# A change to a kernel

A Trainium2 kernel in raw Bass. Each change is traced through the code before it is run; then its result is given, and at the end why.

## The inputs

From the reference program:

~~~python
kernel_name = 'mk_macaron_d1_jaxref_r8_1e8380'
~~~

The reference program's inputs, by name, type and shape:

~~~text
L0_attn_x: float32 [32, 256, 128]
L0_attn_in_w1: float32 [512, 128]
L0_attn_conv_w1: float32 [256, 1, 4]
L0_attn_conv_b1: float32 [256]
L0_attn_xp_w1: float32 [40, 256]
L0_attn_dtp_w1: float32 [256, 8]
L0_attn_dtp_b1: float32 [256]
L0_attn_A_log1: float32 [256, 16]
L0_attn_Dvec1: float32 [256]
L0_attn_out_w1: float32 [128, 256]
L0_attn_in_w2: float32 [512, 128]
L0_attn_conv_w2: float32 [256, 1, 4]
L0_attn_conv_b2: float32 [256]
L0_attn_xp_w2: float32 [40, 256]
L0_attn_dtp_w2: float32 [256, 8]
L0_attn_dtp_b2: float32 [256]
L0_attn_A_log2: float32 [256, 16]
L0_attn_Dvec2: float32 [256]
L0_attn_out_w2: float32 [128, 256]
L0_ffn_gate_w: float32 [8, 128]
L0_ffn_wg: float32 [8, 512, 128]
L0_ffn_wu: float32 [8, 512, 128]
L0_ffn_wd: float32 [8, 128, 512]
~~~

## The kernel

This version passes the check below. Parts that the changes do not touch are left out, as marked.

~~~python
from contextlib import ExitStack
import concourse.bass as bass
from concourse import mybir
ACT = mybir.ActivationFunctionType
ALU = mybir.AluOpType
AX = mybir.AxisListType
F32 = mybir.dt.float32
F32R = mybir.dt.float32r
BF16 = mybir.dt.bfloat16
I32 = mybir.dt.int32
U32 = mybir.dt.uint32
NE = 8
TAPS = 4
# ... lines 14 to 23 stand in the diff
LNEXP = "natural_log_exp_and_others"
def put(heap, item):
    heap.append(item)
    i = len(heap) - 1
    while i and heap[(i - 1) // 2][:2] > item[:2]:
# ... lines 29 to 31 left out
def least(heap):
    top, item = heap[0], heap.pop()
    if heap:
        i, n = 0, len(heap)
        while 2 * i + 1 < n:
# ... lines 37 to 45 left out
class Op:
    def __init__(self, engs, fn, after, behind, ns, pri, table, takes, dma, name, size):
        self.engs, self.fn, self.after, self.behind = engs, fn, after, behind
        self.ns, self.pri, self.table, self.takes = ns, pri, table, takes
        self.dma, self.name = dma, name
        self.size = size
        self.eng = self.value = self.sem = self.seen = self.start = self.end = None
# ... lines 53 to 58 left out
        self.i, self.free, self.last = i, free, []
class Ring:
    def __init__(self, n):
        self.n, self.k, self.slots = n, 0, [[] for _ in range(n)]
    def take(self):
        i = self.k % self.n
        self.k += 1
        s = Slot(i, self.slots[i])
        self.slots[i] = s.last
        return s
class Bank:
    def __init__(self):
        self.bank, self.last, self.open = None, [], 0
# ... lines 72 to 77 left out
class Plan:
# ... lines 79 to 85 left out
    def op(self, eng, fn, after=(), behind=(), ns=200.0, pri=0.0, table=None, takes=None, dma=None, name="", size=0.0):
        engs = (eng,) if isinstance(eng, str) else tuple(eng)
        o = Op(engs, fn, list(after), list(behind), ns, pri, table, takes, dma, name, size)
        self.ops.append(o)
        return o
    def order(self):
# ... lines 92 to 107 left out
        free = {e: 0.0 for e in self.ENGS}
        bank = [(0.0, b, []) for b in self.banks]
# ... lines 110 to 120 left out
        while left:
# ... lines 122 to 205 left out
            for d, wait in o.next:
                d.left -= 1
                d.ready = max(d.ready, o.end + self.LINK.get((e, d.engs[0]), 150.0) if wait else o.end)
# ... lines 209 to 218 left out
    def emit(self, block):
# ... lines 220 to 224 left out
        for o in self.done:
            know = seen[o.eng]
            waits = {}
            for d in sorted(o.after, key=lambda d: -d.end):
                if know.get(d.sem, 0) >= d.value:
                    continue
                waits[d.sem] = max(waits.get(d.sem, 0), d.value)
# ... lines 232 to 235 left out
            if o.dma is not None:
                o.sem, step = o.dma, 16
            elif o.signals:
                o.sem, step = o.eng, 1
            else:
                step = 0
            if step:
                count[o.sem] = count.get(o.sem, 0) + step
                o.value = count[o.sem]
                o.seen = dict(know)
                o.seen[o.sem] = o.value
            queues[o.eng].append((o, waits, step))
        def play(e):
            def run(eng):
                table = None
                for o, waits, step in queues[e]:
                    if e == "act" and o.table not in (None, table):
                        table = o.table
                        eng.preload_act_table_set(table)
                    for s, v in waits.items():
                        eng.wait_ge(self.sems[s], v)
                    ins = o.fn(eng)
                    if DEBUG and ins is not None:
                        o.last_name = ins.ins.name if hasattr(ins, "ins") else ins.name
                    if step:
                        ins.then_inc(self.sems[o.sem], step)
            return run
# ... lines 263 to 266 left out
        block.sync(play("sp"))
def macaron(nc, x, cst, wT, gw, mw, rw, out, F1, F2, U=30.0):
    NB = x.shape[0]
    NT = 2 * NB
    f_ntile = lambda nb: (512 * nb + NE * 127) // 128
# ... lines 272 to 287 left out
    used = [0]
    def sb(name, shape, dt=F32):
        n = 1
        for s in shape[1:]:
# ... lines 292 to 300 stand in the diff
    DG = sb("dg", [128, 2, 2, 128])
    OW = sb("ow", [128, 2, 2, 128])
    AN = sb("an", [128, 2, 2, NS])
    VEC = sb("vec", [128, 2, 2, 2])
    GT = sb("gt", [128, NE])
    ID = sb("id", [128, 128])
# ... lines 307 to 332 stand in the diff
    XS = sb("xs", [128, 2, 2, 128])
    GG = sb("gg", [128, 3, 2, 128])
    RT = sb("rt", [128, 256])
    XR = sb("xr", [128, 2, 2, 128])
    ST = sb("st", [128, 4, 2, 6])
    MV = sb("mv", [128, 4, 2, 2])
    RS = sb("rs", [128, 4, 2, 2])
    LG = sb("lg", [128, 2, 2, NE])
# ... lines 341 to 343 left out
    OH = sb("oh", [128, 1, NE, 16], BF16)
# ... lines 345 to 348 left out
    CAR = sb("car", [128, NC, 5, NE])
    CI = sb("ci", [128, NC, NE], I32)
    NI = 16 * max((b + 3) // 4 for b in F1 + F2)
    IDX = sb("idx", [128, 2, NI])
    RK = sb("rk", [128, 2, NI])
    SLI = sb("sli", [128, 2 * NT], I32)
    PC = sb("pc", [128, NT, 2])
    EI = sb("ei", [1, NX], I32)
    PS = [ctx.enter_context(nc.psum_tensor(f"ps{i}", [128, 512], F32)) for i in (0,)]
    PSB = [ctx.enter_context(nc.psum_tensor(f"psb{i}", [128, 4, 256], F32)) for i in range(2)]
    PSP = [ctx.enter_context(nc.psum_tensor(f"psp{i}", [128, 512], F32)) for i in range(3)]
# ... lines 360 to 365 stand in the diff
    of = out.rearrange("b l d -> (b l) d")
    rows = lambda ap, r, k: ap[128 * r:128 * (r + k), :].rearrange("(k p) d -> p k d", p=128)
    sems = {}
    def sem(name):
        if name not in sems:
            sems[name] = ctx.enter_context(nc.semaphore("s_" + name))
        return name
    for e in Plan.ENGS:
        sem(e)
    P = Plan(sems, list(range(3)), stick=TUNE["stick"])
    op = P.op
# ... lines 377 to 385 stand in the diff
        def tail(self, i=None):
            return self.past[-self.n:]
    def dma(eng_ap_out, eng_ap_in):
        return lambda e: e.dma_start(eng_ap_out, eng_ap_in)
    C0 = Stream("c", 6)
    load = lambda dst, src, after=(), pri=-99.0, size=131072.0: C0.dma(dma(dst, src), after, pri, size)
    stage = [DA[:, :, :, :].rearrange("p a b c -> p (a b c)"), H[:, :, :, :].rearrange("p a b c -> p (a b c)")]
    l_id = load(ID[:, :], cst["ident"])
    l_gt = load(GT[:, :], gw)
# ... lines 395 to 419 stand in the diff
    l_vec = load(VEC[:, :, :, :], mw["vec"], pri=-87)
    l_al = load(AN[:, :, :, :], mw["al"], pri=-87)
    pw = -40.0
    a_exp = op("act", lambda e: e.activation(AN[:, :, :, :], AN[:, :, :, :], ACT.Exp), [l_al], pri=pw, table=LNEXP)
    a_neg = op("dve", lambda e: e.tensor_scalar(AN[:, :, :, :], AN[:, :, :, :], -1.0, None, op0=ALU.mult), [a_exp], pri=pw)
    c_dg = [op("dve", lambda e, d=d, h=h: e.tensor_scalar(DG[:, d, h, :], ID[:, :], VEC[:, d, h, 1:2], None, op0=ALU.mult),
               [l_id, l_vec], pri=pw) for d in range(2) for h in range(2)]
    mfree = [c_tri, c_sel, c_ce, c_mk]
    s_in = stage[1][:, 0:512].rearrange("p (a b) -> p a b", a=2)
# ... lines 429 to 436 stand in the diff
    z_lo = op("dve", lambda e: e.tensor_tensor(ZW[1][:, :, :], s_zw, ZW[0][:, :, :].bitcast(F32), ALU.subtract), [z_hi], pri=pw, ns=602)
    s_dt = XR[:, 0:2, :, :].rearrange("p a b c -> p (a b c)")
    s_dh = YT[:, 0, :]
    dt_done = []
    l_dt = load(s_dt.rearrange("p (a b) -> p a b", a=2), mw["dt"], pri=-85)
    prev = []
    for d in range(2):
        src, dst = s_dt[:, 256 * d:256 * (d + 1)], DTW[:, d, :]
        a = op("act", lambda e, src=src, dst=dst: e.activation(dst, src, ACT.Copy), [l_dt], pri=pw, ns=300)
        b = op("dve", lambda e, src=src, dst=dst: e.tensor_tensor(s_dh, src, dst.bitcast(F32), ALU.subtract), [a, prev], pri=pw)
        b2 = op("dve", lambda e: e.tensor_scalar(s_dh, s_dh, PM[:, 1:2], None, op0=ALU.mult), [b, l_pm], pri=pw)
        c = op("dve", lambda e, dst=dst: e.scalar_tensor_tensor(dst, dst.bitcast(F32), PM[:, 0:1], s_dh, ALU.mult, ALU.add), [b2], pri=pw)
# ... lines 449 to 466 stand in the diff
        fill(c, -97 if c == 0 else -60 + c)
    zero_all = Z0.tail()
    r_ln, r_xn = [Ring(2), Ring(2)], [Ring(1), Ring(NXN - 1)]
    def norm(src, after, pri, r=1):
        s, q = r_xn[r].take(), r_ln[r].take()
        s.i, q.i = s.i + r, q.i + 2 * r
        a = op("dve", lambda e: [e.bn_stats(ST[:, q.i, k, :], src[:, k, :]) for k in range(2)][-1], [after, q.free], pri=pri, ns=400)
        b = op("dve", lambda e: [e.bn_aggr(MV[:, q.i, k, :], ST[:, q.i, k, :]) for k in range(2)][-1], [a], pri=pri, ns=150)
        c = op("pool", lambda e: e.tensor_scalar(RS[:, q.i, :, 0:1], MV[:, q.i, :, 1:2], 1e-5, None, op0=ALU.add), [b, q.free], pri=pri, ns=185)
        d = op("pool", lambda e: e.tensor_tensor(RS[:, q.i, :, 1:2], RS[:, q.i, :, 0:1], PM[:, 2:4].unsqueeze(2), ALU.pow), [c, l_pm], pri=pri, ns=628)
        f = op("dve", lambda e: [e.tensor_scalar(XN[:, s.i, k, :], src[:, k, :], MV[:, q.i, k, 0:1], RS[:, q.i, k, 1:2],
                                                 op0=ALU.subtract, op1=ALU.mult) for k in range(2)][-1], [d, s.free], pri=pri, ns=512)
        q.last += [f]
        return s, f
    r_rt, r_lg, r_oh = Ring(1), Ring(2), Ring(1)
    r_idx, r_dv = [Ring(1), Ring(1)], [Ring(1), Ring(1)]
    r_pt, r_inc = Ring(1), Ring(1)
    st_xn = Stream("sxn", 3)
    class Route:
        def __init__(self, f, c, t0, nb, ci):
            self.f, self.c, self.t0, self.nb, self.ci = f, c, t0, nb, ci
            self.area = area_of[f, c]
            self.col0 = sum(areas[:self.area])
            self.idx = r_idx[f].take()
# ... lines 491 to 496 left out
            self.may_scatter, self.scattered = [], []
        def add(self, b, s, f, pri):
            XNs = XN[:, s.i, :, :]
            gb = self.t0 // 2 + b
            self.xn_stored[b] = st_xn.dma(dma(rows(XND, 2 * gb, 2), XNs), [f, xn_free.get(gb)], pri)
            blk = min(4, self.nb - (b // 4) * 4)
            if b % 4 == 0:
                self.dv, self.idxs, self.dvs = r_dv[self.f].take(), [], []
            lg, j0, f_ = r_lg.take(), 2 * (b % 4), self.f
            g, w = Bank(), r_rt.take()
            t = op("pe", lambda e: [e.matmul(PSP[g.bank][:, 128 * k:128 * (k + 1)], XNs[:, k, :], ID[:, :], is_transpose=True,
                                             start=True, stop=True) for k in range(2)][-1], [f, l_id, w.free, lg.free], takes=g, pri=pri, ns=230, name="rT")
# ... lines 509 to 526 left out
        def rank(self, b0, nb, pri):
            f, ci, ix, dv = self.f, self.ci, self.f, self.dv
            nt, S, c0 = 2 * nb, 16, 4 * b0
# ... lines 530 to 570 left out
        def place(self, pri):
            f, ci, ix, S, cur = self.f, self.ci, self.f, 4 * self.nb, self.cur
            N, PD, EN, BS = CAR[:, ci, cur, :], CAR[:, ci, 2, :], CAR[:, ci, 3, :], CAR[:, ci, 4, :]
# ... lines 574 to 576 left out
            d = op("dve", lambda e: e.tensor_tensor_scan(EN, ONE[:, 0:NE], PD, 0.0, ALU.mult, ALU.add), [c, c_one], pri=pri, ns=80)
            g = op("dve", lambda e: e.tensor_tensor(BS, EN, PD, ALU.subtract), [d], pri=pri, ns=80)
            w = r_inc.take()
            src, last = RK[:, ix, 0:S], [self.idx_w, w.free]
            for k in range(NE):
                t, dst = RA[:, 0:S], INC[:, 64 * (k % 2):64 * (k % 2) + S]
                h = op("dve", lambda e, k=k, t=t: e.tensor_scalar(t, IDX[:, ix, 0:S], float(k), BS[:, k:k + 1], op0=ALU.is_equal, op1=ALU.mult),
                       [g, last], pri=pri, ns=120)
                h2 = op("dve", lambda e, src=src, dst=dst, t=t: e.tensor_tensor(dst, src, t, ALU.add), [h], pri=pri, ns=120)
                src, last = dst, [h2]
            self.slots = op("dve", lambda e, src=src: e.tensor_copy(SLI[:, 2 * self.t0:2 * self.t0 + S], src),
                            [last, [combined.get(self.t0 // 2 + k) for k in range(self.nb)] if f else []], pri=pri, ns=100)
            self.idx.last += [self.slots]
            w.last += [self.slots]
            ej = r_inc.take()
            nj = self.nj
            jv = JV[:, 0:nj]
            src, last = None, [ej.free, l_jv, d]
            for k in range(NE):
                dst = (INC, RA)[k % 2][0:1, 0:nj]
                if k == 0:
                    fn = lambda e, dst=dst: e.tensor_scalar(dst, jv, EN[0:1, 0:1], None, op0=ALU.is_ge)
                else:
                    fn = lambda e, k=k, src=src, dst=dst: e.scalar_tensor_tensor(dst, jv, EN[0:1, k:k + 1], src, ALU.is_ge, ALU.add)
                h = op("dve", fn, [last], pri=pri, ns=120)
                src, last = dst, [h]
            self.eid = op("dve", lambda e: e.tensor_scalar(EI[:, self.col0:self.col0 + nj], src, 7.0, None, op0=ALU.min), [last, self.may_scatter], pri=pri, ns=100)
            ej.last += [self.eid]
    def copy(e, dst, src):
        return e.activation(dst, src, ACT.Copy) if e.engine == mybir.EngineType.Activation else e.tensor_copy(dst, src)
    r_xs = Ring(2)
    ld_xs = Stream("lxs", 2)
    xn_free = {}
    def scatter(R, b, p):
        s = r_xs.take()
        gb = R.t0 // 2 + b
        ld = ld_xs.dma(dma(XS[:, s.i, :, :], rows(XND, 2 * gb, 2)), [R.xn_stored[b], s.free, R.slots], p)
        xn_free[gb] = ld
        last = []
        for k in range(2):
            for j in range(2):
# ... lines 618 to 627 stand in the diff
    stored = {(f, c): [] for f in range(2) for c in range(len((F1, F2)[f]))}
    class Experts:
        def __init__(self, R):
            self.R, self.stored = R, stored[R.f, R.c]
        def tile(self, j, pri, mode):
            R = self.R
            T0, nj, YD = R.col0, R.nj, YSD[R.f, R.c]
            if j % 2 == 0:
                self.xl = r_xl.take()
                k = min(2, nj - j)
                self.ld = ld_xl.dma(dma(XL[:, self.xl.i, 0:k, :], rows(XSD[R.area], j, k)), [R.scattered, zero[R.area], self.xl.free], pri - 1.0)
                self.yo = r_yo.take()
# ... lines 640 to 647 stand in the diff
                while len(regs) < NREG:
                    regs.append(e.alloc_register(f"expert{len(regs)}"))
                i = e.matmul(PSP[g.bank][:, 0:128], src, ID[:, :], is_transpose=True, start=True, stop=True)
                e.reg_load(regs[rg.i], ecol)
# ... lines 652 to 674 stand in the diff
                mode.opens.append(c0)
# ... lines 676 to 698 stand in the diff
            self.ys.append(w)
            if j % 2 == 1 or j == nj - 1:
                k = j % 2 + 1
                o = st_yo.dma(dma(rows(YD, j + 1 - k, k), YO[:, yo.i, 0:k, :]), [self.ys], pri)
                yo.last += [o]
                self.stored.append(o)
        @property
# ... lines 706 to 712 stand in the diff
    ld_x = Stream("lx", NXI)
    def gather(R, b, E, dst, free, srcd, xafter, pri):
        x_s = r_xi.take()
        gb = R.t0 // 2 + b
# ... lines 717 to 719 left out
        ld = ld_x.dma(dma(XI[:, x_s.i, :, :], rows(srcd, 2 * gb, 2)), [xafter, x_s.free], pri)
        got = []
        for k in range(2):
            s = r_g.take()
            gs = []
            for j in range(2):
                col = 2 * (R.t0 + 2 * b + k) + j
                gs.append(op("pool", lambda e, s=s, j=j, col=col: e.indirect_dma_start(
                    out=GG[:, s.i, j, :], out_offset=None, in_=YSD[R.f, R.c], in_offset=bass.IndirectOffsetOnAxis(ap=SLI[:, col:col + 1], axis=0)),
                    [E.ready, R.slots, s.free], ns=1038, pri=pri, dma=sem(f"ga{s.i}"), size=65536.0))
            t = R.t0 + 2 * b + k
            a = op("dve", lambda e, s=s, t=t, k=k: e.scalar_tensor_tensor(
                XI[:, x_s.i, k, :], GG[:, s.i, 0, :], PC[:, t, 0:1], XI[:, x_s.i, k, :], ALU.mult, ALU.add), [gs, ld, R.pc_w], pri=pri, ns=260)
            o = op("dve", lambda e, s=s, t=t, k=k: e.scalar_tensor_tensor(
                dst[:, k, :], GG[:, s.i, 1, :], PC[:, t, 1:2], XI[:, x_s.i, k, :], ALU.mult, ALU.add), [a, free], pri=pri, ns=260)
# ... lines 735 to 738 left out
        x_s.last += got
        combined[gb] = got
        return got
    class Window:
# ... lines 743 to 749 stand in the diff
    def mamba(u, d, xn, xn_w, xr, xr_w):
        W = windows[u]
        f0 = U * (u - TUNE["f0"])
        g, xt = Bank(), r_xt.take()
        per = FL if d else ID
        def trans(e):
            for k in range(2):
# ... lines 757 to 776 stand in the diff
                     [u0, l_vec], behind=[W.opens], pri=W.pri - U, ns=400, table=SILU) for h in range(2)]
        else:
            u0 = None
            uw = [op("act", lambda e, h=h: e.activation(Uu[:, h, :], PSP[g1.bank][:, 256 * h:256 * (h + 1)], ACT.Silu, bias=VEC[:, d, h, 0:1]),
                     [m1, us.free, l_vec], behind=[W.opens], pri=W.pri - U, ns=350, table=SILU) for h in range(2)]
        g1.last += [u0] if u0 else uw
        g2, sz = Bank(), r_sz.take()
# ... lines 784 to 790 stand in the diff
        if TUNE["copyz"]:
            z0 = op(("act", "dve"), lambda e: copy(e, szv, PSP[g2.bank][:, :]), [m2, sz.free], pri=f0, ns=480)
            zw = op("act", lambda e: e.activation(szv, szv, ACT.Silu), [z0], behind=[W.opens], pri=W.pri - U, ns=520, table=SILU)
        else:
            z0 = None
            zw = op("act", lambda e: e.activation(szv, PSP[g2.bank][:, :], ACT.Silu),
                    [m2, sz.free], behind=[W.opens], pri=W.pri - U, ns=480, table=SILU)
        g2.last += [z0 or zw]
        xt.last += [m1, m2]
        W.ops += uw + [zw]
        W.opens += [u0 or m1, z0 or m2]
        fp = U * (u - TUNE["fp"])
        g3, ss = Bank(), r_ss.take()
        S = SS[ss.i]
        def xdbl(e):
            for h in range(2):
# ... lines 807 to 815 stand in the diff
        tmp = DU[:, du.i, :, :].rearrange("p a b -> p (a b)")
        dlv = DL[:, dl.i, :, :].rearrange("p a b -> p (a b)")
        e1 = op("act", lambda e: e.activation(tmp, PSP[g4.bank][:, :], ACT.Abs), [m4, du.free], pri=fp, ns=480)
        e2 = op("act", lambda e: e.activation(tmp, tmp, ACT.Exp, scale=-1.0), [e1], pri=fp, ns=520, table=LNEXP)
        e3 = op("act", lambda e: e.activation(tmp, tmp, ACT.Ln, bias=1.0), [e2], pri=fp, ns=520, table=LNEXP)
        e4 = op("dve", lambda e: e.scalar_tensor_tensor(dlv, PSP[g4.bank][:, :], 0.0, tmp, ALU.max, ALU.add), [e3, dl.free], pri=fp, ns=663)
        g4.last += [e4]
        e5 = op("pool", lambda e: e.tensor_tensor(tmp, dlv, Uu[:, :, :].rearrange("p a b -> p (a b)"), ALU.mult), [e4], pri=fp, ns=1225)
        yb = r_y.take()
        m5 = op("pe", lambda e: [e.matmul(PY[:, 256 * k + 128 * h:256 * k + 128 * (h + 1)], Uu[:, h, 128 * k:128 * (k + 1)], DG[:, d, h, :],
                                          start=k == 0 and h == 0, stop=False, skip_group_check=True) for k in range(2) for h in range(2)][-1],
                [uw, c_dg, yb.free], pri=U * u, ns=900)
        us.last += [m3, e5, m5]
        exps, sums, bw, cw, dls, dus = [], [], [], [], [], []
# ... lines 830 to 847 stand in the diff
                                                              start=True, stop=True) for j in range(4)][-1], [s2, c_sel, bscan[0]], pri=pq[0] - TUNE["bc"] * U, ns=440)
            bw.append(mb)
            gate = [mb, e5, bscan[1]]
            mls = []
            for hf, dst in ((0, oth), (1, raw)):
                ml = op("dve", lambda e, raw=raw, dst=dst, hf=hf: e.tensor_tensor(
                    dst[:, :, :], raw[:, :, :], DU[:, du.i, hf, :].unsqueeze(1).to_broadcast([128, 4, 256]), ALU.mult), gate + mls, pri=pq[0] + (0.01 * hf - TUNE["ml"]) * U, ns=1135)
                mls.append(ml)
            dus.append(mls)
            bscan[:] = []
            for hf, src in ((0, oth), (1, raw)):
                da, hs = r_da.take(), r_h.take()
                p = pq[hf]
                ex = [op("act", lambda e, da=da, j=j, hf=hf, n0=n0: e.activation(
                    DA[:, da.i, j, 1:256], DL[:, dl.i, hf, 1:256], ACT.Exp, scale=AN[:, d, hf, n0 + j:n0 + j + 1]),
                    [e4, da.free, a_neg, z_da], pri=p - TUNE["ex"] * U, ns=400, table=LNEXP) for j in range(4)]
                exps.append(ex)
                sc = op("dve", lambda e, src=src, da=da, hs=hs: e.tensor_tensor_scan(
                    H[:, hs.i, :, :].rearrange("p a b -> p (a b)"), DA[:, da.i, :, :].rearrange("p a b -> p (a b)"),
                    src[:, :, :].rearrange("p a b -> p (a b)"), 0.0, ALU.mult, ALU.add), [mls[hf], ex, hs.free], pri=p - TUNE["ml"] * U, ns=1135)
                da.last += [sc]
                bscan.append(sc)
                hc = op("pool", lambda e, hs=hs, cb=cb: e.tensor_tensor(H[:, hs.i, :, :], H[:, hs.i, :, :], CB[:, cb.i, :, :], ALU.mult),
                        [sc, cw], pri=p, ns=2303)
                cb.last.append(hc)
                yt = op("pe", lambda e, hs=hs, hf=hf, end=n0 == NS - 4: [e.matmul(
                    PY[:, 256 * k + 128 * hf:256 * k + 128 * (hf + 1)], H[:, hs.i, j, 128 * k:128 * (k + 1)], ID[:, :], is_transpose=True,
                    start=False, stop=end, skip_group_check=True) for k in range(2) for j in range(4)][-1], [hc], behind=[m5], pri=p - TUNE["yt"] * U, ns=870)
                hs.last += [yt]
                sums.append(yt)
                dls.append(ex)
        ss.last += bw + [m4]
        dl.last += [dls, e5]
        du.last += [dus]
        pe_ = U * (u + 1 - TUNE["pe"])
        sy = SZ[:, sz.i, :, :]
        yg = op("dve", lambda e: e.tensor_tensor(sy.rearrange("p a b -> p (a b)"), PY[:, :], sy.rearrange("p a b -> p (a b)"), ALU.mult),
                [sums, m5, zw], pri=pe_, ns=602)
        yb.last += [yg]
        g6, yts = Bank(), r_yt.take()
        t6 = op("pe", lambda e: [e.matmul(PSP[g6.bank][:, 256 * h + 128 * k:256 * h + 128 * (k + 1)], sy[:, k, 128 * h:128 * (h + 1)], ID[:, :],
                                          is_transpose=True, start=True, stop=True) for h in range(2) for k in range(2)][-1], [yg, yts.free], takes=g6, pri=pe_, ns=440, name="yT")
# ... lines 890 to 906 left out
    R = {(f, c): None for f in range(2) for c in range(len(chunks[f]))}
    E = {}
    st_x2, st_o = Stream("sx2", 3), Stream("so", 2)
# ... lines 910 to 918 left out
    def ffn1_add(c, b, pri):
        r = chunk(0, c)
        s = r_xi.take()
        ld = ld_x.dma(dma(XI[:, s.i, :, :], rows(xf, r.t0 + 2 * b, 2)), [s.free], pri - 3)
# ... lines 923 to 936 left out
    ahead = min(len(F1), 1 + TUNE["ahead"])
# ... lines 938 to 958 left out
    for c in range(1, len(F1)):
        lo, hi = opens[c], 2 * beg1[c] - 2
# ... lines 961 to 994 left out
    def window_tiles(w):
        W, n = windows[w], len(fill[w])
        for i, (f, c, j) in enumerate(fill[w]):
            E[f, c].tile(j, W.pri - U * TUNE["g0"] + U * TUNE["g1"] * (i + 0.5) / n, W)
    for w in range(2 * NB):
        at(w - 1.5, window_tiles, w)
    box = {}
    def front(b, pri):
        c = max(c for c in range(len(F1)) if beg1[c] <= b)
        xr = r_xr.take()
        XRv = XR[:, xr.i, :, :]
        got = gather(R[0, c], b - beg1[c], E[0, c], XRv, [xr.free, dt_done], xf, [], pri)
# ... lines 1007 to 1013 left out
    def after(b, pri):
# ... lines 1015 to 1017 left out
        x2_st[b] = st_x2.dma(dma(rows(X2D, 2 * b, 2), XRv), w7, pri)
# ... lines 1019 to 1021 left out
    for b in range(NB):
        at(2 * b - TUNE["pg"], front, b, U * (2 * b - TUNE["pg"]))
        at(2 * b - 0.9, unit, b, 0)
        at(2 * b + 0.1, unit, b, 1)
        at(2 * b + 2.05, after, b, U * (2 * b + 2 + TUNE["af"]))
    c = len(F2) - 1
    end = 2 * NB
    for b in range(F2[c]):
        at(end + 2.1, lambda b: scatter(R[1, c], b, U * end + 5), b)
    for i, (k, j) in enumerate(rest):
        at(end + 2.2, lambda k, j, i: E[1, k].tile(j, U * end - 30 + 0.1 * i, None), k, j, i)
    for j in range(nt2[c]):
        at(end + 2.3, lambda j: E[1, c].tile(j, U * end + 10 + j, None), j)
    for b in range(F2[c]):
# ... lines 1036 to 1042 stand in the diff
        DEBUG.append(P)
        if "plan" in DEBUG:
            return
    with nc.Block() as block:
        P.emit(block)
    ctx.close()
DEBUG = []
def host_arrays(inputs):
    import numpy as np
    g = lambda n: np.asarray(inputs[n], dtype=np.float32)
    a = {}
    a["x"] = np.ascontiguousarray(g("L0_attn_x"))
    wg, wu, wd = g("L0_ffn_wg"), g("L0_ffn_wu"), g("L0_ffn_wd")
    a["w_gu"] = np.ascontiguousarray(np.stack([wg, wu], 1).transpose(3, 0, 1, 2))
    a["w_wd"] = np.ascontiguousarray(wd.reshape(NE, 128, 4, 128).transpose(3, 0, 2, 1))
    a["w_gt"] = np.ascontiguousarray(g("L0_ffn_gate_w").T)
    inx, inz, cw, xp, dt, ow, vec, al = [], [], [], [], [], [], [], []
    for s in "12":
        w = g("L0_attn_in_w" + s)
        inx.append(w[:256].T)
        inz.append(w[256:].T)
# ... lines 1064 to 1077 stand in the diff
        al.append(g("L0_attn_A_log" + s).reshape(2, 128, NS).transpose(1, 0, 2))
    for n, v in (("inx", inx), ("inz", inz), ("cw", cw), ("xp", xp), ("dt", dt), ("ow", ow), ("vec", vec), ("al", al)):
        a["m_" + n] = np.ascontiguousarray(np.stack(v, 1))
    f = np.float32
    a["c_ident"] = np.eye(128, dtype=f)
# ... lines 1083 to 1092 stand in the diff
    cc.append(m.reshape(128, NE * 16))
# ... lines 1094 to 1101 stand in the diff
def program(nc, aps, out, F1, F2, **kw):
    pick = lambda p: {k[2:]: v for k, v in aps.items() if k.startswith(p)}
    w = pick("w_")
    macaron(nc, aps["x"], pick("c_"), w, w["gt"], pick("m_"), None, out, F1, F2, **kw)
CH1 = [4, 4, 8, 16]
CH2 = [16, 8, 4, 4]
def kernel(**inputs):
# ... lines 1109 to 1112 left out
    aps = {n: nc.dram_tensor(f"in_{n}", a.shape, F32, kind="ExternalInput").ap() for n, a in arrays.items()}
    out = nc.dram_tensor("out_0_dram", arrays["x"].shape, F32, kind="ExternalOutput").ap()
# ... lines 1115 to 1117 left out
~~~

## The check

Each version is built for the chip and then run in the instruction-level simulator with its race detector on. The run must end, and the outputs must be finite and agree with the reference within bounds. A version can fail by a data race, a semaphore race, a deadlock, NaN or inf, wrong values, a read of memory that it has not written, or a refusal by the build. The simulator fills memory that was never written with NaN and refuses most reads of bytes that still belong to an earlier tile.

## Change 1, to the kernel above

~~~diff
--- before.py
+++ after.py
@@ -14,10 +14,12 @@
 NS = 16
 NQ = 8
 WINQ = 4
-NPARK = 6
+NPARK = 8
 NREG = 8
+NGW = 3
+NCB = 4
 TUNE = dict(f0=0.9, early=1, fp=0.5, up0=0.45, up1=0.075, g0=1.0, g1=0.9, stick=2.0, copyz=1,
-            bc=0.15, cv=0.1, ex=0.1, yt=0.1, ml=0.0, pe=0.0, pg=1.6, ahead=2, split=0.45, cap1=5, cap2=5, rate=9.0, outs=0.8, af=0.2)
+            bc=0.15, gw=0.2, cv=0.1, ex=0.1, yt=0.1, ml=0.0, pe=0.0, pg=1.6, ahead=2, split=0.45, cap1=5, cap2=5, rate=9.0, outs=0.8, af=0.2)
 NXI = 4
 NXN = 3
 SILU = "silu_and_others"
@@ -292,9 +294,9 @@
             n *= s
         used[0] += n * (2 if dt == BF16 else 4)
         return ctx.enter_context(nc.sbuf_tensor(name, shape, dt))
-    GU = [sb(f"gu{i}", [128, NE, 512], F32R) for i in range(4)]
+    GW = [sb(f"gw{i}", [128, NGW, 512]) for i in range(2)]
     WD = sb("wd", [128, NE, 4, 128])
-    WC = sb("wc", [128, 2, TAPS, 256])
+    WC = [sb(f"wc{i}", [128, 2, TAPS, 256], F32R) for i in range(2)]
     ZW = [sb(f"zw{i}", [128, 2, 256], F32R) for i in range(2)]
     XPW = sb("xpw", [128, 2, 2, 128])
     DTW = sb("dtw", [128, 2, 256], F32R)
@@ -307,26 +309,26 @@
     FL = sb("fl", [128, 128])
     TRI = sb("tri", [128, 128], BF16)
     ONE = sb("one", [128, 128], BF16)
-    SEL = sb("sel", [128, 32], F32R)
+    SEL = sb("sel", [128, 16], F32R)
     CE = sb("ce", [128, NE, 16], BF16)
     MK = sb("mk", [128, 128], BF16)
     JV = sb("jv", [1, 80])
     PM = sb("pm", [128, 4])
     DA = sb("da", [128, 4, 4, 256])
     H = sb("h", [128, 3, 4, 256])
-    CB = sb("cb", [128, 2, 4, 256])
+    CB = sb("cb", [128, NCB, 4, 256])
+    CS = sb("cs", [128, 2, 256])
+    ZR = sb("zr", [128, 8, 128])
     Uu = sb("u", [128, 2, 256])
     DL = sb("dl", [128, 2, 2, 256])
     DU = sb("du", [128, 2, 2, 256])
     SZ = sb("sz", [128, 2, 2, 256])
     SS = [sb(f"ss{i}", [128, 256], F32R) for i in range(2)]
-    XT = sb("xt", [128, 260])
-    XH = [sb("xth", [128, 256], F32R), sb("xtl", [128, 256], F32R)]
+    XH = [sb("xth", [128, 260], F32R), sb("xtl", [128, 260], F32R)]
     YT = sb("yt", [128, 2, 256])
     PG = sb("pg", [128, NPARK, 512])
-    PX = [sb("pxh", [128, NPARK, 128], F32R), sb("pxl", [128, NPARK, 128], F32R)]
+    PX = sb("px", [128, NPARK, 128])
     XL = sb("xl", [128, 2, 2, 128])
-    HT = sb("ht", [128, 2, 4, 128])
     YO = sb("yo", [128, 2, 2, 128])
     XI = sb("xi", [128, NXI, 2, 128])
     XN = sb("xn", [128, NXN, 2, 128])
@@ -360,6 +362,7 @@
     PY = PS[0]
     dr = lambda name, rows: nc.dram_tensor(name, (rows, 128), F32, kind="Internal").ap()
     XND, X2D = dr("xn_d", 256 * NB), dr("x2_d", 256 * NB)
+    CD = nc.dram_tensor("c_d", (2 * NB, 16, 256), F32, kind="Internal").ap()
     XSD = [dr(f"xs{i}_d", 128 * n) for i, n in enumerate(areas)]
     YSD = {(f, c): dr(f"ys{f}_{c}_d", 128 * n) for f in range(2) for c, n in enumerate((nt1, nt2)[f])}
     xf = x.rearrange("b l d -> (b l) d")
@@ -377,9 +380,9 @@
     class Stream:
         def __init__(self, name, n):
             self.name, self.n, self.k, self.past = name, n, 0, []
-        def dma(self, fn, after=(), pri=0.0, size=131072.0):
+        def dma(self, fn, after=(), pri=0.0, size=131072.0, ns=475.0):
             d = self.past[-self.n] if len(self.past) >= self.n else None
-            o = op("sp", fn, [after, d], ns=475.0, pri=pri, dma=sem(f"{self.name}{self.k % self.n}"), name=self.name, size=size)
+            o = op("sp", fn, [after, d], ns=ns, pri=pri, dma=sem(f"{self.name}{self.k % self.n}"), name=self.name, size=size)
             self.past.append(o)
             self.k += 1
             return o
@@ -395,25 +398,12 @@
     l_fl = load(FL[:, :], cst["flip"])
     l_jv = load(JV[:, :], cst["jv"])
     l_pm = load(PM[:, :], cst["pm"])
-    k_cc = load(stage[1][:, 0:416], cst["cc"])
+    k_cc = load(stage[1][:, 0:400], cst["cc"])
     cc = lambda dst, a, b: op("pool", lambda e: e.tensor_copy(dst, stage[1][:, a:b]), [k_cc], pri=-98)
-    c_tri, c_sel = cc(TRI[:, :], 0, 128), cc(SEL[:, :], 128, 160)
-    c_ce, c_mk = cc(CE[:, :, :].rearrange("p a b -> p (a b)"), 160, 288), cc(MK[:, :], 288, 416)
+    c_tri, c_sel = cc(TRI[:, :], 0, 128), cc(SEL[:, :], 128, 144)
+    c_ce, c_mk = cc(CE[:, :, :].rearrange("p a b -> p (a b)"), 144, 272), cc(MK[:, :], 272, 400)
     c_one = op("pool", lambda e: e.memset(ONE[:, :], 1.0), pri=-99)
-    z_src = op("pool", lambda e: e.memset(CB[:, :, :, :], 0.0), pri=-99, ns=2000)
-    gstage = Ring(4)
-    gu_done = {}
-    for i in range(NE):
-        s = gstage.take()
-        st = stage[0][:, 1024 * s.i:1024 * (s.i + 1)]
-        ld = load(st.rearrange("p (a b) -> p a b", a=2), wT["gu"][:, i, :, :], [s.free], pri=-95, size=524288.0)
-        for g in range(2):
-            src = st[:, 512 * g:512 * (g + 1)]
-            hi = op("act", lambda e, src=src, g=g, i=i: e.activation(GU[2 * g][:, i, :], src, ACT.Copy), [ld], pri=-90 + i, ns=520)
-            lo = op("dve", lambda e, src=src, g=g, i=i: e.tensor_tensor(
-                GU[2 * g + 1][:, i, :], src, GU[2 * g][:, i, :].bitcast(F32), ALU.subtract), [hi], pri=-90 + i, ns=602)
-            gu_done[i, g] = lo
-            s.last += [hi, lo]
+    z_src = op("pool", lambda e: e.memset(ZR[:, :, :], 0.0), pri=-99, ns=900)
     l_wd = load(WD[:, :, :, :], wT["wd"], pri=-88, size=2097152.0)
     l_xp = load(XPW[:, :, :, :], mw["xp"], pri=-87)
     l_ow = load(OW[:, :, :, :], mw["ow"], pri=-87)
@@ -429,8 +419,15 @@
     l_in = load(s_in, mw["inx"], [mfree], pri=-86)
     s_cw = stage[1][:, 512:2560].rearrange("p (a b c) -> p a b c", a=2, b=TAPS)
     l_cw = load(s_cw, mw["cw"], [mfree], pri=-86)
-    c_wc = [op("pool", lambda e, d=d, k=k: e.tensor_tensor(WC[:, d, k, :], s_in[:, d, :], s_cw[:, d, k, :], ALU.mult),
-               [l_in, l_cw], pri=pw, ns=700) for d in range(2) for k in range(TAPS)]
+    c_wc = []
+    for d in range(2):
+        s_wc = stage[0][:, 1024 * d:1024 * (d + 1)].rearrange("p (a b) -> p a b", a=TAPS)
+        p = [op("pool", lambda e, d=d, k=k, s_wc=s_wc: e.tensor_tensor(s_wc[:, k, :], s_in[:, d, :], s_cw[:, d, k, :], ALU.mult),
+                [l_in, l_cw], pri=pw, ns=700) for k in range(TAPS)]
+        hi = op("act", lambda e, d=d, s_wc=s_wc: e.activation(WC[0][:, d, :, :], s_wc, ACT.Copy), [p], pri=pw, ns=940)
+        lo = op("dve", lambda e, d=d, s_wc=s_wc: e.tensor_tensor(WC[1][:, d, :, :], s_wc, WC[0][:, d, :, :].bitcast(F32), ALU.subtract),
+                [hi], pri=pw, ns=1135)
+        c_wc += [hi, lo]
     s_zw = stage[1][:, 2560:3072].rearrange("p (a b) -> p a b", a=2)
     l_zw = load(s_zw, mw["inz"], pri=-86)
     z_hi = op("act", lambda e: e.activation(ZW[0][:, :, :], s_zw, ACT.Copy), [l_zw], pri=pw, ns=520)
@@ -449,18 +446,17 @@
         prev = [c]
         dt_done.append(c)
     o_s = [op("dve", lambda e, i=i: e.memset(SS[i][96:128, :].bitcast(F32), 1.0), pri=pw) for i in range(2)]
-    z_xt = op("dve", lambda e: e.memset(XT[:, 0:3], 0.0), pri=pw)
-    stage_done = [gu_done[i, g] for i in range(NE) for g in range(2)] + c_wc + [z_hi, z_lo]
+    z_xt = [op("dve", lambda e, i=i: e.memset(XH[i][:, 0:3].bitcast(F32), 0.0), pri=pw) for i in range(2)]
+    stage_done = c_wc + [z_hi, z_lo]
     z_da = op("dve", lambda e: e.memset(DA[:, :, :, 0:1], 0.0), [stage_done], pri=pw)
     Z0 = Stream("z", 4)
-    zs = CB[:, :, :, :].rearrange("p a b c -> p (a b c)").rearrange("p (k d) -> p k d", d=128)
     zero = {}
     def fill(c, pri):
         r0, r1 = 0, areas[c]
         o = []
         while r0 < r1:
-            k = min(16, r1 - r0)
-            o.append(Z0.dma(dma(rows(XSD[c], r0, k), zs[:, 0:k, :]), [z_src], pri, 65536.0 * k))
+            k = min(8, r1 - r0)
+            o.append(Z0.dma(dma(rows(XSD[c], r0, k), ZR[:, 0:k, :]), [z_src], pri, 65536.0 * k))
             r0 += k
         zero[c] = Z0.tail()
     for c in range(len(areas)):
@@ -618,10 +614,12 @@
                 col = 2 * (R.t0 + 2 * b + k) + j
                 last.append(op("pool", lambda e, k=k, col=col: e.indirect_dma_start(
                     out=XSD[R.area], out_offset=bass.IndirectOffsetOnAxis(ap=SLI[:, col:col + 1], axis=0), in_=XS[:, s.i, k, :], in_offset=None),
-                    [ld, R.slots, R.may_scatter], ns=1038, pri=p, dma=sem(f"sc{s.i}"), size=65536.0))
+                    [ld, R.slots, R.may_scatter, zero[R.area]], ns=1038, pri=p, dma=sem(f"sc{s.i}"), size=65536.0))
         s.last += last
         R.scattered += last[-1:]
-    r_xl, r_pk, r_ht, r_yo = Ring(2), Ring(NPARK), Ring(2), Ring(2)
+    r_xl, r_pk, r_yo = Ring(2), Ring(NPARK), Ring(2)
+    r_gw, ld_gw = [Ring(NGW), Ring(NGW)], [Stream("lg", NGW), Stream("lu", NGW)]
+    spregs = []
     r_reg = Ring(NREG)
     regs = []
     ld_xl, st_yo = Stream("lxl", 2), Stream("syo", 2)
@@ -640,8 +638,7 @@
                 self.ys = []
             xl, yo, s = self.xl, self.yo, r_pk.take()
             g = Bank()
-            h, l = PX[0][:, s.i, :], PX[1][:, s.i, :]
-            gate, src = PG[:, s.i, :], XL[:, xl.i, j % 2, :]
+            x, gate, src = PX[:, s.i, :], PG[:, s.i, :], XL[:, xl.i, j % 2, :]
             ecol = EI[0:1, T0 + j:T0 + j + 1]
             rg = r_reg.take()
             def first(e):
@@ -652,23 +649,32 @@
                 return i
             t = op("pe", first, [self.ld, l_id, s.free, R.eid, rg.free], takes=g, pri=pri, ns=110, name="xT")
             xl.last += [t]
-            a = op("act", lambda e: e.activation(h, PSP[g.bank][:, 0:128], ACT.Copy), [t, s.free], pri=pri, ns=160)
-            b = op("dve", lambda e: e.tensor_tensor(l, PSP[g.bank][:, 0:128], h.bitcast(F32), ALU.subtract), [a, s.free], pri=pri, ns=200)
-            g.last += [b]
-            def three(bank, w):
+            a = op(("act", "dve"), lambda e: copy(e, x, PSP[g.bank][:, 0:128]), [t, s.free], pri=pri, ns=160)
+            g.last += [a]
+            def weights(n, pri):
+                w = r_gw[n].take()
                 def run(e):
-                    r = e.snap(regs[rg.i], min_val=0, max_val=NE - 1)
-                    for n, (p, q) in enumerate(((h, w), (h, w + 1), (l, w))):
-                        i = e.matmul(PSP[bank.bank][:, :], p, GU[q][:, bass.ds(r, 1), :], start=n == 0, stop=n == 2)
+                    while len(spregs) < 2:
+                        spregs.append(e.alloc_register(f"row{len(spregs)}"))
+                    e.reg_load(spregs[n], ecol)
+                    r = e.snap(spregs[n], min_val=0, max_val=NE - 1)
+                    return e.dma_start(GW[n][:, w.i, :].unsqueeze(1), wT["gu"][:, bass.ds(r, 1), n, :])
+                return w, ld_gw[n].dma(run, [R.eid, w.free], pri, 262144.0, 870.0)
+            def product(bank, n, w):
+                def run(e):
+                    for k in range(4):
+                        i = e.matmul(PSP[bank.bank][:, 128 * k:128 * (k + 1)], GW[n][:, w.i, 128 * k:128 * (k + 1)], x, start=True, stop=True)
                     return i
                 return run
             g2 = Bank()
-            m = op("pe", three(g2, 0), [a, b, R.eid, gu_all], takes=g2, pri=pri, ns=700, name="gate")
+            w0, l0 = weights(0, pri - TUNE["gw"] * U)
+            m = op("pe", product(g2, 0, w0), [a, l0], takes=g2, pri=pri, ns=870, name="gate")
+            w0.last += [m]
             if mode is None:
                 c = op("act", lambda e: e.activation(gate, PSP[g2.bank][:, :], ACT.Silu), [m, s.free], pri=pri, ns=480, table=SILU)
                 g2.last += [c]
             else:
-                c0 = op("act", lambda e: e.activation(gate, PSP[g2.bank][:, :], ACT.Copy), [m, s.free], pri=pri, ns=480)
+                c0 = op(("act", "dve"), lambda e: copy(e, gate, PSP[g2.bank][:, :]), [m, s.free], pri=pri, ns=480)
                 g2.last += [c0]
                 c = op("act", lambda e: e.activation(gate, gate, ACT.Silu), [c0], behind=[mode.opens], pri=mode.pri - U, ns=520, table=SILU)
                 mode.ops.append(c)
@@ -676,23 +682,19 @@
                 pri = mode.pri + (TUNE["up0"] + mode.n * TUNE["up1"]) * U
                 mode.n += 1
             g3 = Bank()
-            m2 = op("pe", three(g3, 2), [a, b, R.eid, gu_all], behind=[c], takes=g3, pri=pri, ns=700, name="up")
+            w1, l1 = weights(1, pri - TUNE["gw"] * U)
+            m2 = op("pe", product(g3, 1, w1), [a, l1], behind=[c], takes=g3, pri=pri, ns=870, name="up")
+            w1.last += [m2]
             d = op("dve", lambda e: e.tensor_tensor(gate, PSP[g3.bank][:, :], gate, ALU.mult), [c, m2], pri=pri, ns=602)
             g3.last += [d]
-            g4, ht = Bank(), r_ht.take()
-            t2 = op("pe", lambda e: [e.matmul(PSP[g4.bank][:, 128 * k:128 * (k + 1)], gate[:, 128 * k:128 * (k + 1)], ID[:, :],
-                                              is_transpose=True, start=True, stop=True) for k in range(4)][-1], [d, ht.free], takes=g4, pri=pri, ns=440, name="hT")
-            s.last += [t2]
-            v = op(("act", "dve"), lambda e: copy(e, HT[:, ht.i, :, :].rearrange("p a b -> p (a b)"), PSP[g4.bank][:, :]), [t2, ht.free], pri=pri, ns=480)
-            g4.last += [v]
             g5 = Bank()
             def down(e):
                 r = e.snap(regs[rg.i], min_val=0, max_val=NE - 1)
                 for k in range(4):
-                    i = e.matmul(PSP[g5.bank][:, 0:128], HT[:, ht.i, k, :], WD[:, bass.ds(r, 1), k, :], start=k == 0, stop=k == 3)
+                    i = e.matmul(PSP[g5.bank][:, 0:128], gate[:, 128 * k:128 * (k + 1)], WD[:, bass.ds(r, 1), k, :], start=k == 0, stop=k == 3)
                 return i
-            m3 = op("pe", down, [v, R.eid, l_wd, yo.free], takes=g5, pri=pri, ns=900, name="down")
-            ht.last += [m3]
+            m3 = op("pe", down, [d, R.eid, l_wd, yo.free], takes=g5, pri=pri, ns=870, name="down")
+            s.last += [m3]
             rg.last += [m3]
             w = op(("act", "dve"), lambda e: copy(e, YO[:, yo.i, j % 2, :], PSP[g5.bank][:, 0:128]), [m3, yo.free], pri=pri, ns=160)
             g5.last += [w]
@@ -706,7 +708,6 @@
         def ready(self):
             assert len(self.stored) == (self.R.nj + 1) // 2
             return self.stored[-2:]
-    gu_all = [gu_done[i, g] for i in range(NE) for g in range(2)]
     r_g = Ring(3)
     combined = {}
     r_xi = Ring(NXI)
@@ -743,7 +744,8 @@
         def __init__(self, pri):
             self.pri, self.ops, self.opens, self.n = pri, [], [], 0
     windows = [Window(U * (u - 0.5)) for u in range(2 * NB + 1)]
-    r_da, r_h, r_cb, r_y = Ring(4), Ring(3), Ring(2), Ring(1)
+    r_da, r_h, r_cb, r_y, r_cs = Ring(4), Ring(3), Ring(NCB), Ring(1), Ring(2)
+    st_c, ld_c = Stream("cst", 2), Stream("lc", NCB)
     bpair, bscan = [0], [None, None]
     r_u, r_ss, r_dl, r_du, r_sz, r_xt, r_yt = Ring(1), Ring(2), Ring(2), Ring(2), Ring(2), Ring(1), Ring(1)
     hist = []
@@ -757,20 +759,20 @@
                 i = e.matmul(PSP[g.bank][:, 128 * k:128 * (k + 1)], xn[:, 1 - k if d else k, :], per[:, :], is_transpose=True, start=True, stop=True)
             return i
         t = op("pe", trans, [xn_w, l_id, l_fl, xt.free], takes=g, pri=f0, ns=220, name="mT")
-        x0 = op("act", lambda e: e.activation(XT[:, 3:259], PSP[g.bank][:, 0:256], ACT.Copy), [t, xt.free, z_xt], pri=f0, ns=270)
-        x1 = op("act", lambda e: e.activation(XH[0][:, :], PSP[g.bank][:, 0:256], ACT.Copy), [t, xt.free], pri=f0, ns=270)
-        x2 = op("dve", lambda e: e.tensor_tensor(XH[1][:, :], PSP[g.bank][:, 0:256], XH[0][:, :].bitcast(F32), ALU.subtract), [x1, xt.free], pri=f0, ns=330)
-        g.last += [x0, x2]
+        x1 = op("act", lambda e: e.activation(XH[0][:, 3:259], PSP[g.bank][:, 0:256], ACT.Copy), [t, xt.free], pri=f0, ns=270)
+        x2 = op("dve", lambda e: e.tensor_tensor(XH[1][:, 3:259], PSP[g.bank][:, 0:256], XH[0][:, 3:259].bitcast(F32), ALU.subtract), [x1, xt.free], pri=f0, ns=330)
+        g.last += [x2]
         g1 = Bank()
         def conv(e):
             for h in range(2):
                 for k in range(TAPS):
-                    i = e.matmul(PSP[g1.bank][:, 256 * h:256 * (h + 1)], WC[:, d, k, 128 * h:128 * (h + 1)], XT[:, k:k + 256],
-                                 start=k == 0, stop=k == TAPS - 1)
+                    for n, (a, b) in enumerate(((0, 0), (0, 1), (1, 0))):
+                        i = e.matmul(PSP[g1.bank][:, 256 * h:256 * (h + 1)], WC[a][:, d, k, 128 * h:128 * (h + 1)], XH[b][:, k:k + 256],
+                                     start=k == 0 and n == 0, stop=k == TAPS - 1 and n == 2)
             return i
         early = hist[-1]["exps"][max(TUNE["early"], 0)] if hist else []
         us = r_u.take()
-        m1 = op("pe", conv, [x0, c_wc, us.free], behind=[early if TUNE["early"] >= 0 else None], takes=g1, pri=f0, ns=3450, name="conv")
+        m1 = op("pe", conv, [x1, x2, z_xt, c_wc, us.free], behind=[early if TUNE["early"] >= 0 else None], takes=g1, pri=f0, ns=2600, name="conv")
         if TUNE["copyz"]:
             u0 = op("act", lambda e: e.activation(Uu[:, :, :].rearrange("p a b -> p (a b)"), PSP[g1.bank][:, :], ACT.Copy), [m1, us.free], pri=f0, ns=480)
             uw = [op("act", lambda e, h=h: e.activation(Uu[:, h, :], Uu[:, h, :], ACT.Silu, bias=VEC[:, d, h, 0:1]),
@@ -784,7 +786,7 @@
         def zmm(e):
             for k in range(2):
                 for n, (a, b) in enumerate(((0, 0), (0, 1), (1, 0))):
-                    i = e.matmul(PSP[g2.bank][:, 256 * k:256 * (k + 1)], XH[a][:, 128 * k:128 * (k + 1)], ZW[b][:, d, :], start=n == 0, stop=n == 2)
+                    i = e.matmul(PSP[g2.bank][:, 256 * k:256 * (k + 1)], XH[a][:, 3 + 128 * k:3 + 128 * (k + 1)], ZW[b][:, d, :], start=n == 0, stop=n == 2)
             return i
         m2 = op("pe", zmm, [x1, x2, z_lo, sz.free], behind=[m1], takes=g2, pri=f0, ns=700, name="z")
         szv = SZ[:, sz.i, :, :].rearrange("p a b -> p (a b)")
@@ -807,9 +809,13 @@
                 i = e.matmul(PSP[g3.bank][:, 0:256], XPW[:, d, h, :], Uu[:, h, :], start=h == 0, stop=h == 1)
             return i
         m3 = op("pe", xdbl, [uw, l_xp, ss.free, o_s], takes=g3, pri=fp, ns=870, name="xdbl")
-        s1 = op("act", lambda e: e.activation(S[0:104, :], PSP[g3.bank][0:104, 0:256], ACT.Copy), [m3, ss.free, o_s], pri=fp, ns=270)
-        s2 = op("dve", lambda e: e.tensor_tensor(S[64:104, :], PSP[g3.bank][64:104, 0:256], S[64:104, :].bitcast(F32), ALU.subtract), [s1], pri=fp, ns=340)
-        g3.last += [s2]
+        s1 = op("act", lambda e: e.activation(S[0:96, :], PSP[g3.bank][0:96, 0:256], ACT.Copy), [m3, ss.free, o_s], pri=fp, ns=270)
+        cs = r_cs.take()
+        s3 = op("act", lambda e: copy(e, CS[32:48, cs.i, :], PSP[g3.bank][32:48, 0:256]), [m3, cs.free], pri=fp, ns=270)
+        s2 = op("dve", lambda e: e.tensor_tensor(S[64:88, :], PSP[g3.bank][64:88, 0:256], S[64:88, :].bitcast(F32), ALU.subtract), [s1, s3], pri=fp, ns=340)
+        s4 = st_c.dma(dma(CD[u], CS[32:48, cs.i, :]), [s3], fp, 16384.0)
+        cs.last += [s4]
+        g3.last += [s2, s3]
         g4, dl, du = Bank(), r_dl.take(), r_du.take()
         m4 = op("pe", lambda e: [e.matmul(PSP[g4.bank][:, 256 * h:256 * (h + 1)], DTW[:, d, 128 * h:128 * (h + 1)], S[:, :], start=True, stop=True)
                                  for h in range(2)][-1], [s2, dt_done, du.free, dl.free], takes=g4, pri=fp, ns=230, name="dt")
@@ -830,18 +836,9 @@
         for q4 in range(NS // 4):
             n0 = 4 * q4
             pq = [U * (u + (2 * q4 + 1 + h) / NQ) for h in range(2)]
-            cb, cw = r_cb.take(), []
-            for k in range(2):
-                gc = Bank()
-                mc = op("pe", lambda e, gc=gc, k=k, n0=n0: [e.matmul(
-                    PSP[gc.bank][:, 256 * j:256 * (j + 1)], SEL[:, 16 + n0 + 2 * k + j:17 + n0 + 2 * k + j].to_broadcast([128, 128]), S[:, :],
-                    start=True, stop=True) for j in range(2)][-1], [s2, c_sel, cb.free, zero_all], takes=gc, pri=pq[0] - TUNE["bc"] * U, ns=220, name="C")
-                vc = op("act", lambda e, gc=gc, k=k, cb=cb: e.activation(
-                    CB[:, cb.i, 2 * k:2 * k + 2, :].rearrange("p a b -> p (a b)"), PSP[gc.bank][:, :], ACT.Copy), [mc, cb.free, zero_all],
-                    pri=pq[0] - TUNE["cv"] * U, ns=480)
-                gc.last += [vc]
-                cw.append(vc)
-                ss.last.append(mc)
+            cb = r_cb.take()
+            cw = ld_c.dma(dma(CB[:, cb.i, :, :], CD[u, n0:n0 + 4, :].unsqueeze(0).to_broadcast([128, 4, 256])),
+                          [s4, cb.free], pq[0] - TUNE["cv"] * U, 524288.0)
             raw, oth = PSB[bpair[0] % 2], PSB[(bpair[0] + 1) % 2]
             bpair[0] += 1
             mb = op("pe", lambda e, raw=raw, n0=n0: [e.matmul(raw[:, j, :], SEL[:, n0 + j:n0 + j + 1].to_broadcast([128, 128]), S[:, :],
@@ -1036,7 +1033,7 @@
         at(end + 4, ffn2_out, c, b, U * (end + 2))
     for t, _, fn, args in sorted(agenda, key=lambda a: a[:2]):
         fn(*args)
-    op("sp", lambda e: e.nop(), [st_o.tail(), st_x2.tail(), st_xn.tail(), st_yo.tail(), zero_all, C0.tail()], pri=1e9, name="end")
+    op("sp", lambda e: e.nop(), [st_o.tail(), st_c.tail(), st_x2.tail(), st_xn.tail(), st_yo.tail(), zero_all, C0.tail()], pri=1e9, name="end")
     P.order()
     if DEBUG:
         print("sbuf", used[0], "busy", {k: round(v / 1000, 1) for k, v in P.busy.items()}, "ops", len(P.done))
@@ -1064,14 +1061,14 @@
         cw.append(np.broadcast_to(g("L0_attn_conv_w" + s)[:, 0, :].T[None], (128, TAPS, 256)))
         q = g("L0_attn_xp_w" + s)
         m = np.zeros((128, 256), np.float32)
-        m[0:40] = q
-        m[40:48] = q[0:8]
-        m[64:104] = q
+        m[0:24] = m[64:88] = q[0:24]
+        m[24:32] = q[0:8]
+        m[32:48] = q[24:40]
         xp.append(m.T.reshape(2, 128, 128).transpose(1, 0, 2))
         r = np.zeros((128, 256), np.float32)
         t = g("L0_attn_dtp_w" + s).T
-        r[0:8] = r[40:48] = r[64:72] = t
-        r[104] = r[105] = g("L0_attn_dtp_b" + s)
+        r[0:8] = r[24:32] = r[64:72] = t
+        r[96] = r[97] = g("L0_attn_dtp_b" + s)
         dt.append(r)
         ow.append(g("L0_attn_out_w" + s).T.reshape(2, 128, 128).transpose(1, 0, 2))
         vec.append(np.stack([g("L0_attn_conv_b" + s), g("L0_attn_Dvec" + s)], -1).reshape(2, 128, 2).transpose(1, 0, 2))
@@ -1083,10 +1080,9 @@
     a["c_flip"] = np.ascontiguousarray(np.eye(128, dtype=f)[::-1])
     t = np.arange(128)
     tri = -(t[:, None] >= t[None, :]).astype(f)
-    sel = np.zeros((128, 32), f)
+    sel = np.zeros((128, 16), f)
     for n in range(16):
         sel[8 + n, n] = sel[72 + n, n] = 1
-        sel[24 + n, 16 + n] = sel[88 + n, 16 + n] = 1
     cc = [tri, sel, np.broadcast_to(np.arange(NE, dtype=f)[None, :, None], (128, NE, 16)).reshape(128, -1)]
     m = np.ones((128, NE, 16), f)
     m[:, :, 0] = 0
@@ -1094,8 +1090,8 @@
     a["c_cc"] = np.ascontiguousarray(np.concatenate(cc, 1))
     a["c_jv"] = (128 * np.arange(80, dtype=f))[None]
     pm = np.zeros((128, 4), f)
-    pm[0:8, 0] = pm[64:72, 0] = pm[104, 0] = 1
-    pm[40:48, 1] = pm[105, 1] = 1
+    pm[0:8, 0] = pm[64:72, 0] = pm[96, 0] = 1
+    pm[24:32, 1] = pm[97, 1] = 1
     pm[:, 2:4] = -0.5
     a["c_pm"] = pm
     return a
~~~

### Trace

1. Hunks in order.
 - Constants: NPARK 6 to 8, new NGW=3 and NCB=4.
 - SBUF: GU, XT, HT and the second PX leave. GW, CS, ZR and a hi/lo WC pair arrive. CB goes to 4 slots, XH to 260 columns, SEL to 16.
 - DRAM `CD` [2NB,16,256] is new, and `Stream.dma` gains `ns`.
 - Setup: the constant columns move, the GU staging goes, and zero fills come from ZR. WC is built through stage[0], and `z_xt` clears XH.
 - Scatter also waits on `zero[R.area]`.
 - Experts: weights are fetched by SP through a register, gate/up are produced transposed, and the hT step goes.
 - Mamba: conv uses three fp32r products. C travels PSUM, CS, CD, CB.
 - Host: rows of xp, dt and pm move, and sel narrows to 16 columns.

2. Space. GU frees 4·8·512·4 = 65536 bytes per partition. WC adds 8192, GW 12288, CB 8192, CS 2048, ZR 4096 and PG 4096; XT, HT and PX shrink. The total falls well below the passing one.

3. Constants. `cc` is 128+16+128+128 = 400 columns, matching `stage[1][:, 0:400]` and the cuts 128, 144, 272, 400. `l_in` overwrites columns 0:512 only after `mfree`, which holds all four copies.

4. Does WC staging collide with DA? For d=0 the pool writes stage[0] columns 0:1024, for d=1 1024:2048. `hi` waits `[p]`, `lo` waits `hi`, and both go into `c_wc`. `stage_done = c_wc + [z_hi, z_lo]` gates `z_da`, which gates every `ex`. H, which is stage[1], is first written by `sc`, which waits on `ex`, so the reads of s_in, s_cw and s_zw are over too. Closed.

5. Zero fills. An area of, say, 40 tiles now needs 5 DMAs. `zero[c] = Z0.tail()` names the last four, but the fifth waits on the first through `past[-4]`, so the tail covers all. `[z_src]` orders the memset of ZR before the reads. Scatter waits on the tail, so a zero cannot land over a scattered row.

6. Conv indices. `z_xt` writes columns 0:3 of both XH, `x1`/`x2` write 3:259. Tap k=0 reads 0:256 and k=3 reads 3:259; column 259 is never read. `m1` waits `x1, x2, z_xt, c_wc`. Later windows leave columns 0:3 alone, and `xt.last += [m1, m2]` guards the overwrite. Could h=1's start lose h=0's sum? `first_mm` clears bits over the bank, not data (the Trainium skill's PSUM page), and h=0 has finished its 12 products by then. The three pairs are hi·hi, hi·lo, lo·hi. `zmm` shifts its slices by 3, consistent with the new layout. The odd fp32r start (12 bytes) is a multiple of the element size; the skill's SBUF page asks for no more.

7. xp/dt rows. PSUM rows 0:24 and 64:88 hold dt and B, 24:32 dt again, 32:48 C, the rest zeros from zero columns of XPW. `s1` writes S[0:96]; S[96:128] stays 1.0 from `o_s`. `s2` turns 64:88 into the low part. The dt product is then hi·hi (0:8), hi·lo (24:32, kept as low by pm column 1), lo·hi (64:72), and bias hi/lo on rows 96 and 97. SEL picks 8+n and 72+n, which are B hi and B lo. Are rows 88:96 a stale source? `s1` writes them as zero. Closed.

8. C path. `s3` (ACT, partitions 32:48, legal start) reads g3 after `m3`. Would `s2` on DVE collide with it in the bank? `s2` waits `[s1, s3]`. `g3.last += [s2, s3]` holds the bank. `s4` writes `CD[u]` after `s3`; `cs.last += [s4]` protects the CS slot. The load of CB waits `[s4, cb.free]`. Since a completed semaphore means the data has landed (the skill's DMA page), the DRAM read follows the write. u runs 0 to 2NB-1, n0 is 0, 4, 8, 12, so indices stay inside. `cw` is now one op and `hc` waits `[sc, cw]`; both `hc` enter `cb.last`, so slot 0 is reloaded at the fifth quad only after them. The source broadcasts along partitions, each destination element is named once. CS no longer needs a hi/lo sum because it is plain fp32.

9. Expert weights. `run` is played after the waits, so `reg_load` reads EI after `R.eid`. Each DMA uses `spregs[n]`, overwritten only by a later instruction in the same SP sequencer. Host `w_gu` is [128, NE, 2, 512], so `[:, ds(r,1), n, :]` is [128,1,512], matching `GW[n][:, w.i, :].unsqueeze(1)`. Tile 0 uses slot 0, tile 3 slot 0 again after `w.free` = tile 0's gate or up; the stream's semaphore also has three, with each DMA behind the third previous. No two in flight share one.

10. Arithmetic. GW chunk k as stationary and x [d, token] as moving give [f, token] in columns 128k. The four starts in one bank each complete alone, so nothing is accumulated across them. `down` uses gate chunk k as [f, token] with WD[:, r, k, :] as [f, d], giving [token, d]; host `w_wd` has exactly that order. hT was the transposition now unnecessary. Its waits go with it, and `m3` takes over `d`.

11. Releases. `s.last += [m3]` covers PX (m and m2 precede d, hence m3) and PG. `g.last += [a]`, `g2.last`, `g3.last` and `g5.last` each name the sole reader. `c0` may now sit on DVE, but `c` waits it as data.

12. Can the rings hang? `c` is behind `mode.opens`, which includes later tiles' `c0`. A `c0` of tile j needs `l0(j)`, which needs gate `m(j-3)`, not any Silu. Only up-weight `l1(j)` needs `m2(j-3)`, hence an earlier Silu; no `c0` depends on `l1`. The park ring grows to 8, loosening the only link that closes over Silu. Would SP block `l0` behind `l1`? Queues are filled from `self.done`, which `order()` computes with the dependences; its body is left out, as is bank choice, so this rests on the same mechanism for all streams.

13. End. `st_c.tail()` is awaited; weight and C loads have consumers. Extra semaphores number 2+4+3+3 = 12.

14. Weighing. No step leaves an unordered access, missing writer or wrong index. The riskiest new access is the CB read of CD through DRAM, closed by `[s4, cb.free]`; next is the register-addressed weight load, closed by `[R.eid, w.free]`. The remaining doubt is builder behaviour for SP registers and odd fp32r offsets. The forecast is a pass.

Verdict before the run: it passes the check (chance of passing: 82 in 100).

### Result

The version passed the check.

## Why change 1 passed

A near version read memory that it had not written, or went out of bounds:

~~~text
RuntimeError: Attempt to read data for sbuf tensor ss0 (id: 38) accessed memory that's partially uninitialized
~~~

From that version to this one:

~~~diff
--- before.py
+++ after.py
@@ -746,5 +746,5 @@
     windows = [Window(U * (u - 0.5)) for u in range(2 * NB + 1)]
     r_da, r_h, r_cb, r_y, r_cs = Ring(4), Ring(3), Ring(NCB), Ring(1), Ring(2)
-    st_c, ld_c = Stream("sc", 2), Stream("lc", NCB)
+    st_c, ld_c = Stream("cst", 2), Stream("lc", NCB)
     bpair, bscan = [0], [None, None]
     r_u, r_ss, r_dl, r_du, r_sz, r_xt, r_yt = Ring(1), Ring(2), Ring(2), Ring(2), Ring(2), Ring(1), Ring(1)
@@ -810,5 +810,5 @@
             return i
         m3 = op("pe", xdbl, [uw, l_xp, ss.free, o_s], takes=g3, pri=fp, ns=870, name="xdbl")
-        s1 = op("act", lambda e: e.activation(S[0:88, :], PSP[g3.bank][0:88, 0:256], ACT.Copy), [m3, ss.free, o_s], pri=fp, ns=270)
+        s1 = op("act", lambda e: e.activation(S[0:96, :], PSP[g3.bank][0:96, 0:256], ACT.Copy), [m3, ss.free, o_s], pri=fp, ns=270)
         cs = r_cs.take()
         s3 = op("act", lambda e: copy(e, CS[32:48, cs.i, :], PSP[g3.bank][32:48, 0:256]), [m3, cs.free], pri=fp, ns=270)
~~~

The place easiest to break is the matrix `S`, whose row layout the change moves. `m4` reads `S[:, :]`, all 128 partitions, and so does `mb`. Each row therefore needs a writer, even one whose weight in `DTW` or `SEL` is zero.

In this version `o_s` writes `SS[i][96:128, :]` once, and `s1` writes `S[0:96, :]`, so the two meet at 96. Rows 88:96 come from zero columns of `XPW`: the host fills `m[0:24]`, `m[24:32]`, `m[32:48]` and `m[64:88]` only. `m3` waits on `o_s`, and `m4` waits on `s2`, which waits on `s1`.

The near version wrote `S[0:88, :]`, the end of the last useful row. Rows 88:96 of `ss0` then had no writer, and the message names `ss0` as "partially uninitialized". The reader is likely `m4` or `mb`, since the message names no instruction. The rule comes from the check and the message: a read of unwritten bytes of `S` by `m4` or `mb` is refused. The old kernel's `S[0:104, :]` overlapped `o_s`, so it had no gap.

The other differing line renames a stream. `Stream("sc", 2)` would have used semaphores `sc0` and `sc1`, which scatter already uses through `dma=sem(f"sc{s.i}")`. "cst" keeps them apart. What that collision alone would do was not run.

On a chip. No chip run of this version is shown, and a pass in the simulator leaves that open.

The trace in hindsight. The forecast was right. Step 7 decided it: it asked about rows 88:96 and closed them with `s1`, while `S[96:128]` stays from `o_s`. Steps 8 and 9 close the CB load and the weight load by printed waits.

Step 12 is false three times. "no `c0` depends on `l1`": `t` waits `s.free`, an earlier tile's `m3`, which follows that tile's `d`, `m2` and `l1`. "the only link that closes over Silu": `rg.free` is an earlier `m3` as well. "not any Silu" falls by the same chain: `m(j-3)` waits `a`, so `t`, so `s.free`, an earlier `m3` behind a Silu. These point to earlier tiles.

Step 13 counts 12 semaphores correctly but does not test their names against scatter's. Step 12 also rests on the left-out body of `order()`. The pass settles, for build and simulator only, the doubts on SP registers and odd fp32r offsets.

To carry over. When a change moves the rows of a matrix that a matmul reads on all 128 partitions, add up the written row ranges to 128, zero-weighted rows included; and compare each new semaphore name with names generated elsewhere.
